# A change to a kernel

A Trainium2 kernel in raw Bass. Each change is traced through the code before it is run; then its result is given, and at the end why.

## The inputs

From the reference program:

~~~python
kernel_name = 'mk_xattn_ffn_d2_seqx_r8_28faa9'
~~~

The reference program's inputs, by name, type and shape:

~~~text
x: float32 [4, 512, 128]
ctx_1024: float32 [4, 77, 128]
mask_BxSxS2_ik0: int32 [4, 512, 77]
L0_xattn_fm_w: float32 [8, 8]
L0_xattn_fm_b: float32 [8]
L0_xattn_fc_w: float32 [128, 256]
L0_xattn_fc_b: float32 [128]
L0_ffn_gate_W: float32 [128, 8]
L0_ffn_W1: float32 [8, 128, 64]
L0_ffn_b1: float32 [8, 64]
L0_ffn_W2: float32 [8, 64, 128]
L0_ffn_b2: float32 [8, 128]
L0_ffn_Ws1: float32 [128, 64]
L0_ffn_bs1: float32 [64]
L0_ffn_Ws2: float32 [64, 128]
L0_ffn_bs2: float32 [128]
L0_ffn_route_scale: float32 []
L1_xattn_Wq: float32 [128, 128]
L1_xattn_bq: float32 [128]
L1_xattn_Wk: float32 [128, 128]
L1_xattn_bk: float32 [128]
L1_xattn_Wv: float32 [128, 128]
L1_xattn_bv: float32 [128]
L1_xattn_Wo: float32 [128, 128]
L1_xattn_bo: float32 [128]
L1_ffn_gate_w: float32 [8, 128]
L1_ffn_gate_up_w: float32 [8, 1024, 128]
L1_ffn_down_w: float32 [8, 128, 512]
~~~

## The kernel

This version passes the check below. Parts that the changes do not touch are left out, as marked.

~~~python
from contextlib import ExitStack
import concourse.bass as bass
from concourse import mybir
F32 = mybir.dt.float32
F32R = mybir.dt.float32r
BF16 = mybir.dt.bfloat16
I32 = mybir.dt.int32
ALU = mybir.AluOpType
ACT = mybir.ActivationFunctionType
AX = mybir.AxisListType
P = 128
NB, SEQ, D = 4, 512, 128
NI = SEQ // P
KEYS = 77
HEADS, HD, FD = 16, 8, 16
GH = 4
NG = HEADS // GH
GK = GH * KEYS
R = P // GH
E0, H0 = 8, 64
E1, F1 = 8, 512
NT = NB * NI
CH = 2
ROWS = NT * P
NBLK = CH * NT + E1 - 1
EPS = 1e-5
BIG = 3.0e38
SCALE = float(D) ** -0.5
UNUSED = -1.0e4
RING = 4
STEPS = NB * NG
def maxima(G, part):
    if part == 2:
        return [(NB - 1, n) for n in range(NI)] if G == 2 * NG - 1 else []
    if G < 2 * NG:
        b, n = G // NG + 1, NI * (G % NG) + 2 * part
    elif G < 3 * NG - 1:
        b, n = NB - 1, NI * (G % NG + 1) + 2 * part
    else:
        return []
    return [(b, n), (b, n + 1)]
TURN_MAX = {NG - 1: 1, 2 * NG - 1: 2, 3 * NG - 2: 3}
TURN_KEYS = {2: 1, NG: 2, 2 * NG + 1: 3}
TURN_XN = {1: 2, NG + 1: 3}
EARLY = 2
ACT_APPLY = ((3, 0), (3, 1))
GR = 32
FC_ROW = 3 * E0 + 1
BR = 3 * GR
HOT_POOL = range(22, 26)
HOT_ACT = range(26, 32)
AHEAD = 2
ACT_Y = 1
RING_D = 4
HOT_ORDER = [0, 1, 2, 3, 4, 5, 6, 7, 22, 23, 26, 8, 9, 27, 10, 11, 12, 24, 28, 13, 14, 29, 15, 16, 25, 17, 18, 30, 19, 20, 31, 21]
XR = 4
UNROLL = 8
PACK = 6
LOOP0 = 4
LOOP1 = LOOP0 + (NBLK - 1 - LOOP0) // UNROLL * UNROLL
LAST_Y = NBLK - 3
def two_layer_kernel(nc, A, out):
    with ExitStack() as ctx:
        def sem(name):
            return ctx.enter_context(nc.semaphore(name))
        def sb(name, shape, dt=F32, at=ctx):
            return at.enter_context(nc.sbuf_tensor(name, shape, dt))
        ps = ctx.enter_context(nc.psum_tensor("ps", [P, 8, 512], F32))
        bank = [ps[:, i, :] for i in range(8)]
# ... lines 70 to 132 left out
        KT = sb("KT", [P, NB * KEYS], at=l0)
        VT = sb("VT", [P, NB * KEYS], at=l0)
# ... lines 135 to 150 left out
        hh = sb("hh", [P, 2, F1])
        hhT = sb("hhT", [P, 2, 4, P])
        xg = sb("xg", [P, XR, D])
        xghi = sb("xghi", [P, 2, P], F32R)
        xglo = sb("xglo", [P, 2, P], F32R)
        yb = sb("yb", [P, 2, D])
        yl = sb("yl", [P, 3, D])
        m_kq = sb("m_kq", [1, NBLK * E1])
        scm = sb("scm", [P, 2, NI])
# ... lines 160 to 165 left out
        uphi = sb("uphi", [P, E1 * 2 * F1], F32R)
        dnT = sb("dnT", [P, E1 * F1])
        onehot = sb("onehot", [P, CH, NT, E1])
        wgt = sb("wgt", [P, CH, NT])
# ... lines 170 to 172 left out
        before = sb("before", [P, E1, E1])
# ... lines 174 to 203 left out
        xn_dram = nc.dram_tensor("xn_dram", (ROWS, D), F32, kind="Internal").ap()
        y_dram = nc.dram_tensor("y_dram", (CH * ROWS + NBLK * P, D), F32, kind="Internal").ap()
        XT3 = (5, 0, 5, 0)
        def load_sem(name):
            return sem("ld_" + name)
# ... lines 209 to 233 left out
        dve_cnt, pe_rank, dve_hot, pe_inv, dve_idx = (sem(n) for n in ("dve_cnt", "pe_rank", "dve_hot", "pe_inv", "dve_idx"))
        pe_xg, dve_xg, pe_up, act_gl, dve_h, pe_hT, act_hT, pe_y1, dve_y1 = (
            sem(n) for n in ("pe_xg", "dve_xg", "pe_up", "act_gl", "dve_h", "pe_hT", "act_hT", "pe_y1", "dve_y1"))
        pool_last = sem("pool_last")
        act_bhot, dve_first = sem("act_bhot"), sem("dve_first")
# ... lines 239 to 243 left out
        y_loaded = [[sem(f"y_loaded{c}{b}") for b in range(NB)] for c in range(CH)]
        act_y, act_y1, dve_y, dve_out = sem("act_y"), sem("act_y1"), sem("dve_y"), sem("dve_out")
        x_dram = A["x"].rearrange("b (p i) d -> b p i d", p=P)
        out_dram = out.rearrange("b (p i) d -> b p i d", p=P)
# ... lines 248 to 250 left out
        def row(name):
            return A[name].rearrange("(a n) -> a n", a=1)
        def col(name):
            return A[name].rearrange("(n a) -> n a", a=1)
        def everywhere(name, n=P):
            return A[name].partition_broadcast(n)
        block = ctx.enter_context(nc.Block())
        N_SMALL = 8
        @block.sync
        def _(sp):
# ... lines 261 to 276 left out
            def up_weights(e):
                sp.dma_start(uplo[:, 2 * F1 * e:2 * F1 * (e + 1)].bitcast(F32), A["up"][e]).then_inc(ld_up[e], 16)
# ... lines 279 to 290 left out
            for e in range(E1):
                sp.dma_start(dnT[:, e * F1:(e + 1) * F1], A["down"][e]).then_inc(ld_dn[e], 16)
            for b in range(NB):
                sp.wait_ge(xn2_ready[1][b], NI)
# ... lines 295 to 308 left out
        def wide(ap, *shape):
            return ap.to_broadcast(list(shape))
        @block.gpsimd
        def _(g):
            link = [0]
            def ordered(ins):
                link[0] += 1
                ins.then_inc(pool_const, 1)
                g.wait_ge(pool_const, link[0])
            def band(t, pattern, mult, width, base=0):
                ordered(g.affine_select(out=t, in_=t, compare_op=ALU.is_ge, fill=0.0, base=base,
                                        pattern=pattern, channel_multiplier=mult))
                ordered(g.affine_select(out=t, in_=t, compare_op=ALU.is_ge, fill=0.0, base=width - 1 - base,
                                        pattern=[[-s, n] for s, n in pattern], channel_multiplier=-mult))
            def layernorm_rstd(k, b):
                g.wait_ge(dve_mv, k * NB + b + 1)
                ordered(g.tensor_scalar(rstd[:, b, :], mv[:, b, :, 1], EPS, None, ALU.add))
                power = g.tensor_tensor(rstd[:, b, :], rstd[:, b, :], neghalf[:, :], ALU.pow)
                if (k, b) in ACT_APPLY:
                    ordered(power)
                    ordered(g.tensor_scalar(nmean[:, :], mv[:, b, :, 0], -1.0, None, ALU.mult))
                    g.tensor_tensor(nmr[:, k - 2, b, :], nmean[:, :], rstd[:, b, :], ALU.mult).then_inc(pool_rstd, 1)
                else:
                    power.then_inc(pool_rstd, 1)
# ... lines 333 to 338 left out
            def spread_keys(b, g0, g1):
                n = g1 - g0
                g.tensor_tensor(kb[:, b, g0:g1, :].bitcast(F32R).rearrange("p g (j k) -> p g j k", j=GH),
                                wide(kst[:, g0:g1, b * KEYS:(b + 1) * KEYS].unsqueeze(2), P, n, GH, KEYS),
                                wide(maskJ[:, :].unsqueeze(1).unsqueeze(3), P, n, GH, KEYS), ALU.mult).then_inc(pool_kb, 1)
            def round_queries(b, q):
                if b >= 2:
                    g.wait_ge(pe_max, HEADS * (b - 1))
                g.wait_ge(act_qs, NG * b + q + 1)
                g.tensor_copy(qh[:, b % 2, q, :], qs[:, b, q, :]).then_inc(pool_qh, 1)
# ... lines 349 to 401 left out
            def const(t, value=None, **iota):
                if value is not None:
                    ordered(g.memset(t, value))
                else:
                    ordered(g.iota(t, allow_small_or_imprecise_dtypes=True, **iota))
# ... lines 407 to 428 left out
            def gather(k):
                if k >= XR:
                    g.wait_ge(pe_xg, k - XR + 1)
                g.indirect_dma_start(xg[:, k % XR, :], None, xn_dram,
                                     bass.IndirectOffsetOnAxis(ap=src_row[:, k:k + 1], axis=0)).then_inc(gathered[k % XR], 16)
            def scatter(k):
                if k >= LAST_Y:
                    g.wait_ge(act_y1, k - LAST_Y + 1)
                else:
                    g.wait_ge(dve_y1, k + 1)
                g.indirect_dma_start(y_dram, bass.IndirectOffsetOnAxis(ap=dst_row[:, k:k + 1], axis=0),
                                     yl[:, k - LAST_Y, :] if k >= LAST_Y else yb[:, k % 2, :], None).then_inc(scattered[k % 2], 16)
            g.wait_ge(dve_posf, 1)
            for n in HOT_POOL:
# ... lines 443 to 456 left out
        def _(v):
            link = [0]
            routed = [0]
            def step(ins):
                if routed[0]:
                    routed[0] += 1
                    ins.then_inc(dve_route, 1)
                else:
                    link[0] += 1
                    ins.then_inc(dve_link, 1)
            def settle():
                if routed[0] > 1:
                    v.wait_ge(dve_route, routed[0] - 1)
                else:
                    v.wait_ge(dve_link, link[0])
            def layernorm_stats(b):
                for i in range(NI):
                    step(v.bn_stats(stats[:, b, i, :], x[:, b, i, :]))
                settle()
                for i in range(NI):
                    ins = v.bn_aggr(mv[:, b, i, :], stats[:, b, i, :])
                    if i < NI - 1:
                        step(ins)
                settle()
                ins.then_inc(dve_mv, 1)
            def layernorm_apply(k, b):
                v.wait_ge(pool_rstd, k * NB + b + 1)
                for i in range(NI):
                    v.tensor_scalar(xn[:, b, i, :], x[:, b, i, :], mv[:, b, i, 0:1], rstd[:, b, i:i + 1],
                                    ALU.subtract, ALU.mult).then_inc(dve_xn if k < 2 else xn2_ready[k - 2][b], 1)
            def first_best(t0, t1, src, best, onehot_):
                t, n = slice(t0, t1), t1 - t0
                def w(i):
                    return wide(r_m[:, i, t].unsqueeze(2), P, n, E0)
# ... lines 491 to 500 left out
            def second_best(t0, t1):
                t = slice(t0, t1)
                step(v.scalar_tensor_tensor(out=r_a[:, t, :], in0=r_o1[:, t, :], scalar=-BIG, in1=r_s[:, t, :],
                                            op0=ALU.mult, op1=ALU.add))
                settle()
                first_best(t0, t1, r_a, 2, r_o2)
            def best_weights(t0, t1):
                m, t = r_m, slice(t0, t1)
                step(v.tensor_tensor(m[:, 4, t], m[:, 0, t], m[:, 2, t], ALU.add))
                settle()
                step(v.reciprocal(m[:, 5, t], m[:, 4, t]))
                settle()
                step(v.tensor_tensor(m[:, 0, t], m[:, 0, t], m[:, 5, t], ALU.mult))
                step(v.tensor_tensor(m[:, 2, t], m[:, 2, t], m[:, 5, t], ALU.mult))
                settle()
            def max_of(b, n):
                g, i = divmod(n, NI)
                v.wait_ge(pe_max, HEADS * b + n + 1)
                if n == 0 and b >= 2:
                    v.wait_ge(pe_nmT, NG + b - 2)
                v.tensor_reduce(mx[:, b % 2, i, GH * g:GH * g + GH],
                                bank[4 + n % 2][:, 0:GK].rearrange("p (j k) -> p j k", j=GH), AX.X, ALU.max).then_inc(dve_max, 1)
# ... lines 523 to 533 left out
            def fold(n):
                v.wait_ge(pe_fold, n + 1)
                if n < 2:
                    v.tensor_scalar((KT, VT)[n][:, :], bank[4][:, 0:NB * KEYS], bqkv[:, 1 + n:2 + n], None, ALU.add).then_inc(dve_fold, 1)
                elif n < 4:
                    v.tensor_copy((keyA, keyc)[n - 2][:, :], bank[4][:, 0:NB * KEYS]).then_inc(dve_fold, 1)
                else:
                    v.wait_ge(ld_small, 16 * N_SMALL)
                    v.tensor_tensor(Vo[:, :, 0:D], bank[4][0:KEYS, :].rearrange("k (b d) -> k b d", b=NB),
                                    wide(bo[0:KEYS, :].unsqueeze(1), KEYS, NB, D), ALU.add).then_inc(dve_fold, 1)
            def gate_scores(part, t0, t1):
                t = slice(t0, t1)
                v.wait_ge(act_lg, part + 1)
                step(v.tensor_scalar(r_s[:, t, :], r_s[:, t, :], 1.0, None, ALU.add))
                settle()
                step(v.reciprocal(r_s[:, t, :], r_s[:, t, :]))
                settle()
                step(v.tensor_scalar(r_s[:, t, :], r_s[:, t, :], route_scale[:, 0:1], None, ALU.mult))
                settle()
# ... lines 553 to 569 left out
            def attention_out(b):
                v.wait_ge(pe_fc, b + 1)
                v.tensor_tensor(x[:, b, :, :].rearrange("p i d -> p (i d)"), bank[0 if b == NB - 2 else 7],
                                x[:, b, :, :].rearrange("p i d -> p (i d)"), ALU.add).then_inc(dve_x, 1)
                v.wait_ge(dve_x, b + 1)
                layernorm_stats(b)
# ... lines 576 to 617 left out
            def copy_gates(b):
                v.wait_ge(pe_gT, b + 1)
                v.tensor_copy(gT3[:, b, :], bank[7 if b >= 2 else 5].bitcast(BF16)[0:BR, 0:SEQ]).then_inc(dve_gT, 1)
            def gated(b, c):
                n = 4 * b + c
                if c == 0 and b >= 2:
                    v.wait_ge(pe_y, b - 1)
                v.wait_ge(act_h, 5 * b + c + 1)
                v.wait_ge(pe_G, n + 1)
                v.tensor_tensor(hg[:, b % 2, c, :], hraw[:, n % 2, :], bank[3 + n % 2], ALU.mult).then_inc(dve_hg, 1)
            def moe_out(b):
                v.wait_ge(pe_y, b + 1)
                xs = x[:, b, :, :].rearrange("p (a i) d -> p a (i d)", a=2)
                v.tensor_tensor(xs, ps[:, 5:7, 0:2 * D], xs, ALU.add).then_inc(dve_x, 1)
                v.wait_ge(dve_x, NB + b + 1)
                layernorm_stats(b)
            def low_weights(e):
                cols = slice(2 * F1 * e, 2 * F1 * (e + 1))
                v.wait_ge(act_hi, e + 1)
                v.tensor_tensor(uplo[:, cols], uplo[:, cols].bitcast(F32), uphi[:, cols].bitcast(F32), ALU.subtract)\
                    .then_inc(dve_lo, 1)
# ... lines 639 to 679 left out
            def softmax_shift(b):
                v.wait_ge(pe_s1, b + 1)
                if b >= 2:
                    v.wait_ge(act_s1, NI * (b - 1))
                step(v.tensor_reduce(scm[:, b % 2, :], bank[1 + b % 2][:, 0:NI * KEYS].rearrange("p (i k) -> p i k", i=NI),
                                     AX.X, ALU.max))
                settle()
                v.tensor_scalar(shift[:, b % 2, :], scm[:, b % 2, :], -BIG / 2, -SCALE, ALU.max, ALU.mult).then_inc(dve_s1, 1)
# ... lines 688 to 725 left out
            def chosen(src, onehot_):
                step(v.scalar_tensor_tensor(out=r_b[:, :, :], in0=src, scalar=0.0, in1=iota8[:, :, :],
                                            op0=ALU.is_equal, op1=ALU.mult))
                settle()
                step(v.tensor_reduce(r_m[:, 1, :], r_b[:, :, :], AX.X, ALU.max))
                settle()
                step(v.tensor_tensor(onehot_[:, :, :], r_b[:, :, :], wide(r_m[:, 1, :].unsqueeze(2), P, NT, E1), ALU.is_equal))
                settle()
            chosen(r_a[:, :, :], r_o1)
            step(v.scalar_tensor_tensor(out=r_a[:, :, :], in0=r_o1[:, :, :], scalar=-BIG, in1=r_a[:, :, :],
                                        op0=ALU.mult, op1=ALU.add))
            settle()
            v.tensor_reduce(r_m[:, 2, :], r_a[:, :, :], AX.X, ALU.max).then_inc(dve_g, 1)
            v.wait_ge(dve_g, EARLY + 2)
            step(v.tensor_tensor(r_s[:, :, :], r_a[:, :, :], wide(r_m[:, 2, :].unsqueeze(2), P, NT, E1), ALU.subtract))
            settle()
            chosen(r_s[:, :, :], r_o2)
            v.tensor_tensor(cnt[:, 0:NT, :], r_o1[:, :, :], r_o2[:, :, :], ALU.add).then_inc(dve_cnt, 1)
            step(v.tensor_copy(onehot[:, 0, :, :], r_o1[:, :, :]))
            step(v.tensor_copy(onehot[:, 1, :, :], r_o2[:, :, :]))
            v.wait_ge(act_lg, EARLY + 2)
            step(v.tensor_scalar(r_m[:, 4, :], r_m[:, 3, :], 1.0, None, ALU.add))
            settle()
            step(v.reciprocal(wgt[:, 0, :], r_m[:, 4, :]))
            settle()
            step(v.tensor_tensor(wgt[:, 1, :], r_m[:, 3, :], wgt[:, 0, :], ALU.mult))
            rank = bank[6][:, 0:(NT + 1) * E1].rearrange("p (t e) -> p t e", e=E1)
            v.wait_ge(pool_pad, 1)
            v.wait_ge(pe_rank, 1)
            step(v.tensor_scalar(m_ni[:, 0, :], rank[:, NT, :], float(P - 1), None, ALU.add))
            settle()
            step(v.tensor_scalar(m_ni[:, 1, :], m_ni[:, 0, :], 7, None, ALU.logical_shift_right))
            settle()
            step(v.tensor_tensor(m_lt[:, :, :], wide(m_ni[:, 1, :].unsqueeze(1), P, E1, E1), before[:, :, :], ALU.mult))
            settle()
            step(v.tensor_reduce(m_bb[:, :], m_lt[:, :, :], AX.X, ALU.add))
            settle()
            step(v.tensor_tensor(m_ce[:, :], m_bb[:, :], m_ni[:, 1, :], ALU.add))
            step(v.scalar_tensor_tensor(out=m_at[:, :, :], in0=wide(m_bb[:, :].unsqueeze(1), P, NT, E1), scalar=float(P),
                                        in1=rank[:, 0:NT, :], op0=ALU.mult, op1=ALU.add))
            settle()
            step(v.tensor_tensor(m_pe[:, :, :, :], onehot[:, :, :, :], wide(m_at[:, :, :].unsqueeze(1), P, CH, NT, E1), ALU.mult))
            settle()
            step(v.tensor_reduce(m_pos[:, :].rearrange("p (c t) -> p c t", c=CH), m_pe[:, :, :, :], AX.X, ALU.add))
            settle()
            step(v.tensor_copy(m_posi[:, 0, :], m_pos[:, :]))
            settle()
            step(v.tensor_scalar(m_posi[:, 1, :], m_posi[:, 0, :], P - 1, None, ALU.bitwise_and))
            step(v.tensor_scalar(m_posi[:, 2, :], m_posi[:, 0, :], 7, None, ALU.logical_shift_right))
            settle()
            v.tensor_copy(m_posf[:, :], m_posi[:, 1, :]).then_inc(dve_posf, 1)
            step(v.tensor_copy(m_blk[:, :], m_posi[:, 2, :]))
            settle()
            v.tensor_tensor(b_one[:, :, :], wide(m_blk[:, :].unsqueeze(2), P, CH * NT, NBLK),
                            wide(iota_kb[:, :].unsqueeze(1), P, CH * NT, NBLK), ALU.is_equal).then_inc(dve_bhot, 1)
            v.wait_ge(dve_posf, 1)
            for n in range(HOT_POOL[0]):
                v.tensor_scalar(r_hot[:, n, :], iota_r[:, :], m_posf[:, n:n + 1], 2.0 ** n / 64,
                                ALU.is_equal, ALU.mult).then_inc(dve_rhot, 1)
            step(v.tensor_tensor(m_k[:, :, :], wide(m_ce[0:1, :].unsqueeze(1), 1, NBLK, E1),
                                 wide(iota_k[0:1, :].unsqueeze(2), 1, NBLK, E1), ALU.is_le))
            settle()
            step(v.tensor_reduce(m_kf[:, :], m_k[:, :, :], AX.X, ALU.add))
            v.wait_ge(pe_inv, 1)
            found = bank[5][:, 0:NBLK]
            bits = found.bitcast(I32)
            high, low, dhigh, dlow = (row_i[:, i, :] for i in range(4))
            step(v.tensor_scalar(high, bits, 12, (P - 1) * NT, ALU.logical_shift_right, ALU.bitwise_and))
            step(v.tensor_scalar(low, bits, 23, NT - 1, ALU.logical_shift_right, ALU.bitwise_and))
            settle()
            v.tensor_tensor(src_row[:, :], high, low, ALU.bitwise_or).then_inc(dve_src, 1)
            settle()
            step(v.tensor_scalar(m_kf[:, :], m_kf[:, :], float(E1 - 1), None, ALU.min))
            settle()
            v.tensor_copy(blk_e[:, :], m_kf[:, :]).then_inc(dve_first, 1)
            step(v.tensor_copy(used[:, :], m_ce[0:1, E1 - 1:E1]))
            end = NBLK - PACK + 3
            body = slice(LOOP0, end)
            step(v.tensor_copy(m_pack[:, body], m_kf[:, LOOP0 - 2:end - 2]))
            for j in range(1, PACK):
                settle()
                step(v.scalar_tensor_tensor(out=m_pack[:, body], in0=m_kf[:, LOOP0 - 2 + j:end - 2 + j],
                                            scalar=float(E1 ** j), in1=m_pack[:, body], op0=ALU.mult, op1=ALU.add))
            settle()
            v.tensor_copy(blk_es[:, body], m_pack[:, body]).then_inc(dve_hot, 1)
            step(v.tensor_scalar(dhigh, bits, 11, (P - 1) * CH * NT, ALU.logical_shift_right, ALU.bitwise_and))
            step(v.tensor_scalar(dlow, bits, 23, CH * NT - 1, ALU.logical_shift_right, ALU.bitwise_and))
            step(v.scalar_tensor_tensor(out=row_f[:, :], in0=found, scalar=0.0, in1=pad_row[:, :], op0=ALU.is_equal, op1=ALU.mult))
            settle()
            step(v.tensor_tensor(dhigh, dhigh, dlow, ALU.bitwise_or))
            settle()
            v.tensor_tensor(dst_row[:, :], dhigh, row_f[:, :], ALU.add).then_inc(dve_idx, 1)
            def split_xg(k, s):
                v.wait_ge(pe_xg, k + 1)
                v.tensor_copy(xghi[:, s, :], bank[7][:, 0:P]).then_inc(dve_xg, 1)
                v.wait_ge(dve_xg, 2 * k + 1)
                v.tensor_tensor(xglo[:, s, :], bank[7][:, 0:P], xghi[:, s, :].bitcast(F32), ALU.subtract).then_inc(dve_xg, 1)
            def gate_up(k, s, first=False):
                v.wait_ge(act_gl, k + 1)
                if not first:
                    v.wait_ge(pe_hT, k - 1)
                v.tensor_tensor(hh[:, s, :], gl[:, s, :], bank[2 + s], ALU.mult).then_inc(dve_h, 1)
            def copy_y(k, s, first=False):
                v.wait_ge(pe_y1, k + 1)
                if not first:
                    v.wait_ge(scattered[s], 8 * k - 8 * s)
                v.tensor_copy(yb[:, s, :], bank[6][:, 0:D]).then_inc(dve_y1, 1)
            def block_step(k, s, first=False):
                split_xg(k + 1, 1 - s)
                copy_y(k - 2, s, first)
                gate_up(k, s)
            split_xg(0, 0)
            for k in range(2):
                split_xg(k + 1, 1 - k)
                gate_up(k, k, first=True)
            for k in range(2, LOOP0):
                block_step(k, k % 2, first=True)
            with v.Fori(LOOP0, LOOP1, UNROLL) as k0:
                for j in range(UNROLL):
                    block_step(k0 + j, j % 2)
            for k in range(LOOP1, NBLK - 1):
                block_step(k, k % 2)
            gate_up(NBLK - 1, (NBLK - 1) % 2)
            def first_rows(b):
                v.wait_ge(y_loaded[0][b], 16)
                for i in range(NI):
                    v.scalar_tensor_tensor(out=x[:, b, i, :], in0=yc[0][:, b, i, :], scalar=wgt[:, 0, b * NI + i:b * NI + i + 1],
                                           in1=x[:, b, i, :], op0=ALU.mult, op1=ALU.add).then_inc(dve_y, 1)
            for b in range(ACT_Y):
                first_rows(b)
                v.wait_ge(dve_y, (b + 1) * NI)
                v.wait_ge(y_loaded[1][b], 16)
                for i in range(NI):
                    ins = v.scalar_tensor_tensor(out=x[:, b, i, :], in0=yc[1][:, b, i, :],
                                                 scalar=wgt[:, 1, b * NI + i:b * NI + i + 1],
                                                 in1=x[:, b, i, :], op0=ALU.mult, op1=ALU.add)
                    if i < NI - 1:
                        step(ins)
                settle()
                ins.then_inc(dve_out, 1)
            for b in range(ACT_Y, NB):
                first_rows(b)
                if b == ACT_Y:
                    v.wait_ge(pool_last, 1)
            for b in range(ACT_Y, NB):
                v.wait_ge(dve_y, (b + 1) * NI)
                v.wait_ge(act_y, (b - ACT_Y + 1) * NI)
                v.tensor_tensor(x[:, b, :, :], x[:, b, :, :], yc[1][:, b, :, :], ALU.add).then_inc(dve_out, 1)
        @block.scalar
        def _(s):
            def copy_xT(k, b, src):
                s.wait_ge(pe_xT, k * NB + b + 1)
                s.activation(xnT[:, b, :], src, ACT.Copy).then_inc(xT_ready, 1)
            s.wait_ge(ld_l0, 16)
            s.activation(warm[:, 0:1], fmb, ACT.Exp)
            s.wait_ge(dve_bz, 1)
            s.wait_ge(pe_kz, 1)
            def keys(g):
                s.activation(kst[:, g, 0:NB * KEYS], bank[3 + g][:, 0:NB * KEYS], ACT.Exp, bias=bz[:, 0:1], scale=sgn)\
                    .then_inc(act_kst, 1)
            def copy_vx(b):
                s.wait_ge(pe_vt, b + 1)
                s.activation(Vx[0:KEYS, b, :], bank[6 if b == 0 else 7][0:KEYS, :], ACT.Copy).then_inc(act_vx, 1)
            def queries(b, g0, n):
                s.wait_ge(pe_z, b + 1)
                s.activation(qs[:, b, g0:g0 + n, :], ps[:, g0:g0 + n, :], ACT.Exp, bias=bz[:, 0:1], scale=sgn).then_inc(act_qs, n)
            def copy_mT0(g):
                s.wait_ge(pe_nmT, g + 1)
                if g >= 2:
                    s.wait_ge(shifted[0][g - 2], 16)
                s.activation(mT[0:GH, g % 2, :], bank[7][0:GH, :], ACT.Copy, scale=-1.0).then_inc(act_mT, 1)
            def copy_mT(b):
                s.wait_ge(pe_nmT, NG + b)
                if b <= 2:
                    s.wait_ge(shifted[0][NG - 1 if b == 1 else NG - 2], 16)
                s.activation(mT[:, b % 2, :], bank[4][0:HEADS, :], ACT.Copy, scale=-1.0).then_inc(act_mT, 1)
            def copy_oT(G):
                s.wait_ge(pe_av, G + 1)
                if G >= 2:
                    s.wait_ge(pe_T, G - 1)
                s.activation(oT[:, G % 2, :], bank[6], ACT.Copy).then_inc(act_oT, 1)
            def copy_onT(b, pair):
                s.wait_ge(pe_onT, b * NI + 2 * pair + 2)
                s.activation(onT[:, 2 * pair:2 * pair + 2, :, :].rearrange("p i a t -> p (i a t)"),
                             bank[7], ACT.Copy).then_inc(act_onT, 2)
            for g in range(NG - 1):
                keys(g)
            copy_xT(0, 0, bank[0])
            keys(NG - 1)
            for g in range(NG):
                queries(0, g, 1)
            copy_mT0(0)
            copy_xT(0, 1, bank[6])
            queries(1, 0, 2)
            queries(1, 2, 2)
            copy_mT0(1)
            s.wait_ge(pool_zero, 1)
            copy_vx(0)
            s.wait_ge(dve_zero, 1)
            def gate_exp(part, t0, t1):
                s.wait_ge(pe_lg, part + 1)
                s.activation(r_s[:, t0:t1, :],
                             bank[5 if part < EARLY else 0][:, t0 * E0:t1 * E0].rearrange("p (i e) -> p i e", i=t1 - t0),
                             ACT.Exp, scale=-1.0).then_inc(act_lg, 1)
            for G in range(STEPS):
                b, g = divmod(G, NG)
                turned = g == NG - 1 and b + 2 < NB
                if turned:
                    queries(b + 2, 0, 2)
                    queries(b + 2, 2, 2)
                    copy_oT(G - 1)
                    copy_mT(b + 1)
                if G < STEPS:
                    for h in range(2):
                        p = 2 * G + h
                        if p == RING // 2:
# ... lines 942 to 967 left out
            def high_weights(e):
                cols = slice(2 * F1 * e, 2 * F1 * (e + 1))
                s.wait_ge(ld_up[e], 16)
                s.activation(uphi[:, cols], uplo[:, cols].bitcast(F32), ACT.Copy).then_inc(act_hi, 1)
            def gelu0(b, c):
                n = 5 * b + c
                s.wait_ge(pe_h, n + 1)
                if c < 4:
                    m = 4 * b + c
                    if m >= 2:
                        s.wait_ge(dve_hg, m - 1)
                    s.activation(hraw[:, m % 2, :], bank[1 + n % 2], ACT.Gelu, bias=b1[:, c:c + 1]).then_inc(act_h, 1)
                else:
                    if b >= 2:
                        s.wait_ge(pe_y, b - 1)
                    s.activation(hs[:, b % 2, :], bank[1 + n % 2][:, 0:SEQ // 2], ACT.Gelu, bias=bs1[:, 0:1]).then_inc(act_h, 1)
            for b in range(NB):
                for c in range(5):
                    gelu0(b, c)
                    if b == 0 and c == 0:
                        copy_oT(STEPS - 1)
                    if b == 0 and c in (2, 3):
                        copy_onT(NB - 1, c - 2)
                    if b == 1 and c in (0, 1):
                        copy_xT(1, EARLY + c, bank[0])
                    if b == 1 and c == 4:
                        gate_exp(EARLY, EARLY * NI, NT)
                if b < NB - 1:
                    high_weights(2 * b)
                    high_weights(2 * b + 1)
            def softmax_exp(b):
                s.wait_ge(dve_s1, b + 1)
                for i in range(NI):
                    s.activation(pr[:, b, i, :], bank[1 + b % 2][:, i * KEYS:(i + 1) * KEYS], ACT.Exp,
                                 bias=shift[:, b % 2, i:i + 1], scale=SCALE).then_inc(act_s1, 1)
            def normalised(k, b):
                s.wait_ge(pool_rstd, k * NB + b + 1)
                for i in range(NI):
                    s.activation(xn[:, b, i, :], x[:, b, i, :], ACT.Identity, bias=nmr[:, k - 2, b, i:i + 1],
                                 scale=rstd[:, b, i:i + 1]).then_inc(xn2_ready[k - 2][b], 1)
            def copy_probs(b):
                s.wait_ge(pe_pT, b + 1)
                if b >= 2:
                    s.wait_ge(pe_o1, b - 1)
                s.activation(prT[:, b % 2, :], bank[3][0:KEYS, :], ACT.Copy).then_inc(act_pT, 1)
            copy_xT(2, 0, bank[0])
            high_weights(6)
            copy_xT(2, 1, bank[0])
            high_weights(7)
            softmax_exp(0)
            copy_probs(0)
            copy_xT(2, 2, bank[0])
            softmax_exp(1)
            copy_probs(1)
            copy_xT(2, 3, bank[0])
            softmax_exp(2)
            copy_probs(2)
            softmax_exp(3)
            copy_probs(3)
            normalised(3, 0)
            normalised(3, 1)
            copy_xT(3, 0, bank[XT3[0]])
            copy_xT(3, 1, bank[XT3[1]])
            copy_xT(3, 2, bank[XT3[2]])
            copy_xT(3, 3, bank[XT3[3]])
            s.wait_ge(dve_g, EARLY + 2)
            s.activation(r_m[:, 3, :], r_m[:, 2, :], ACT.Exp).then_inc(act_lg, 1)
            def distance(i):
                n = HOT_ACT[i]
                if i >= RING_D:
                    s.wait_ge(act_rhot, i - RING_D + 1)
                s.activation(dist[:, i % RING_D, :], iota_r[:, :], ACT.Square, bias=m_posf[:, n:n + 1], scale=-1.0).then_inc(act_dist, 1)
            def hot_rows(i):
                n = HOT_ACT[i]
                s.wait_ge(act_dist, i + 1)
                s.activation(r_hot[:, n, :], dist[:, i % RING_D, :], ACT.Relu, bias=token[:, n:n + 1], scale=minus[:, n:n + 1])\
                    .then_inc(act_rhot, 1)
            s.wait_ge(pool_pad, 1)
            s.wait_ge(dve_posf, 1)
            for i in range(len(HOT_ACT) + AHEAD):
                if i < len(HOT_ACT):
                    distance(i)
                if i == AHEAD + 1:
                    s.wait_ge(dve_bhot, 1)
                    s.activation(b_hot[:, :, :], b_one[:, :, :], ACT.Copy, scale=pcol[:, 0:1]).then_inc(act_bhot, 1)
                if i >= AHEAD:
                    hot_rows(i - AHEAD)
            def gelu(k, s_, first=False):
                s.wait_ge(pe_up, k + 1)
                if not first:
                    s.wait_ge(dve_h, k - 1)
                s.activation(gl[:, s_, :], bank[s_], ACT.Gelu).then_inc(act_gl, 1)
            def copy_hT(k, s_, first=False):
                s.wait_ge(pe_hT, k + 1)
                if not first:
                    s.wait_ge(pe_y1, k - 1)
                s.activation(hhT[:, s_, :, :].rearrange("p c t -> p (c t)"), bank[4], ACT.Copy).then_inc(act_hT, 1)
            gelu(0, 0, first=True)
            for k in range(1, LOOP0):
                gelu(k, k % 2, first=k < 2)
                copy_hT(k - 1, (k - 1) % 2, first=k < 3)
            with s.Fori(LOOP0, LOOP1, UNROLL) as k0:
                for j in range(UNROLL):
                    gelu(k0 + j, j % 2)
                    copy_hT(k0 + j - 1, 1 - j % 2)
            def last_y(k):
                s.wait_ge(pe_y1, k + 1)
                s.activation(yl[:, k - LAST_Y, :], bank[6][:, 0:D], ACT.Copy).then_inc(act_y1, 1)
            for k in range(LOOP1, NBLK):
                gelu(k, k % 2)
                copy_hT(k - 1, (k - 1) % 2)
            last_y(LAST_Y)
            copy_hT(NBLK - 1, (NBLK - 1) % 2)
            for k in range(LAST_Y + 1, NBLK):
                last_y(k)
            s.wait_ge(dve_idx, 1)
            for b in range(ACT_Y, NB):
                s.wait_ge(y_loaded[1][b], 16)
                for i in range(NI):
                    s.activation(yc[1][:, b, i, :], yc[1][:, b, i, :], ACT.Copy,
                                 scale=wgt[:, 1, b * NI + i:b * NI + i + 1]).then_inc(act_y, 1)
        @block.tensor
        def _(pe):
            def mm(out_, lhsT, rhs, start=True, stop=True):
                return pe.matmul(out_, lhsT, rhs, start=start, stop=stop, skip_group_check=True)
            def transpose_xn(k, b, dst, fills=0):
                for i in range(NI):
                    if 0 < i <= fills:
                        mm(bank[3], identb[:, :], wide(identb[:, :].unsqueeze(1), P, 4, P))
                    if k < 2:
                        pe.wait_ge(dve_xn, (k * NB + b) * NI + i + 1)
                    else:
                        pe.wait_ge(xn2_ready[k - 2][b], i + 1)
                    ins = pe.transpose(dst[:, i * P:(i + 1) * P], xn[:, b, i, :], ident[:, :])
                ins.then_inc(pe_xT, 1)
            def spread(src, cols, n, bank0):
                for g in range(NG):
                    ins = mm(bank[bank0 + g][:, 0:n], Wz[R * g:R * g + R, :], src[R * g:R * g + R, cols])
                return ins
            def turn_keys(b, dst):
                for g in range(NG):
                    ins = pe.transpose(dst[0:KEYS, g * P:(g + 1) * P], kst[:, g, b * KEYS:(b + 1) * KEYS], ident[:, :])
                ins.then_inc(pe_vt, 1)
            def queries(b):
                pe.wait_ge(xT_ready, b + 1)
                if b == 1:
                    pe.wait_ge(act_qs, NG)
                elif b >= 2:
                    pe.wait_ge(act_ex, 2 * (NG * (b - 2) + 3))
                spread(xnT[:, b, :], slice(0, SEQ), SEQ, 0).then_inc(pe_z, 1)
            def fill(n, to=7):
                for _ in range(n):
                    mm(bank[to], identb[:, :], wide(identb[:, :].unsqueeze(1), P, 4, P))
            def max_job(b, n):
                g, i = divmod(n, NI)
                k = HEADS * b + n
                if b == 0 and i == 0:
                    pe.wait_ge(pool_kb, g + 1)
                elif n == 0:
                    pe.wait_ge(pool_kb, NG + b)
                if n == 0 and b >= 2:
                    pe.wait_ge(act_mT, NG + b - 1)
                if i == 0:
                    pe.wait_ge(pool_qh, NG * b + g + 1)
                if k >= 2:
                    pe.wait_ge(dve_max, k - 1)
                mm(bank[4 + n % 2][:, 0:GK], qh[:, b % 2, g, i * P:(i + 1) * P], kb[:, b, g, :]).then_inc(pe_max, 1)
            def turn_max0(g):
                pe.wait_ge(dve_max, NI * (g + 1))
                if g >= 1:
                    pe.wait_ge(act_mT, g)
                for i in range(NI):
                    ins = pe.transpose(bank[7][0:GH, i * P:(i + 1) * P], mx[:, 0, i, GH * g:GH * g + GH], ident[:, :])
                ins.then_inc(pe_nmT, 1)
            def turn_max(b):
                pe.wait_ge(dve_max, HEADS * (b + 1))
                for i in range(NI):
                    ins = pe.transpose(bank[4][0:HEADS, i * P:(i + 1) * P], mx[:, b % 2, i, :], ident[:, :])
                ins.then_inc(pe_nmT, 1)
            def scores(G):
                b, g = divmod(G, NG)
                pe.wait_ge(shifted[b % 2][g], 16 * (b // 2 + 1))
                if G == 0:
                    pe.wait_ge(act_qs, NG * 2)
                elif g == NG - 1 and b + 2 < NB:
                    pe.wait_ge(act_qs, NG * (b + 3))
                else:
                    pe.wait_ge(act_ex, 2 * G)
                for j in range(GH):
                    rows = slice(R * j, R * j + R)
                    ins = mm(bank[j], kst[rows, g, b * KEYS:b * KEYS + P], qs[rows, b, g, :])
                    if j % 2:
                        ins.then_inc(pe_sc, 1)
            def values(G):
                b, g = divmod(G, NG)
                pe.wait_ge(act_ex, 2 * G + 2)
                if g == 0:
                    pe.wait_ge(act_vx, b + 1)
                if G >= 1:
                    pe.wait_ge(act_oT, G)
                for j in range(GH):
                    ins = mm(bank[6][R * j:R * j + R, :], Vx[:, b, g * P + R * j:g * P + R * j + R],
                             ex[:, (2 * G + j // 2) % RING, j % 2, :])
                ins.then_inc(pe_av, 1)
            def turn_values(G):
                b, g = divmod(G + 2, NG)
                pe.wait_ge(act_oT, G + 1)
                if G >= 1:
                    pe.wait_ge(dve_on, G)
                if G + 1 in TURN_KEYS:
                    pe.wait_ge(act_vx, TURN_KEYS[G + 1] + 1)
                if G + 1 in TURN_XN:
                    pe.wait_ge(xT_ready, TURN_XN[G + 1] + 1)
# ... lines 1181 to 1189 left out
            def turn_on(b, pair, dst):
                for i in range(2):
                    for a in range(2):
                        at = (2 * i + a) * P
                        ins = pe.transpose(dst[:, at:at + P], on[:, b % 2, 2 * pair + i, a * P:(a + 1) * P], ident[:, :])
                ins.then_inc(pe_onT, 2)
            def project(b, dst):
                pe.wait_ge(ld_w, 16)
                pe.wait_ge(pool_bias, 1)
                pe.wait_ge(act_onT, (b + 1) * NI)
                for i in range(NI):
                    for a in range(2):
                        mm(dst[:, i * D:(i + 1) * D], onT[:, i, a, :], fcT[:, a, :], a == 0, False)
                    ins = mm(dst[:, i * D:(i + 1) * D], wide(onecol[:, 0:1], BR, P), b2s[:, :], False, True)
                ins.then_inc(pe_fc, 1)
            def gate_logits(b, last, dst):
                pe.wait_ge(ld_small, 16 * N_SMALL)
                pe.wait_ge(xT_ready, NB + b + 1)
                for i in range(NI):
                    at = (b * NI + i) * E0
                    ins = mm(dst[:, at:at + E0], xnT[:, b, i * P:(i + 1) * P], gate0)
                if last:
                    ins.then_inc(pe_lg, 1)
            def fold(n):
# ... lines 1214 to 1339 left out
            def spread_gates(b, c):
                m = 4 * b + c
                if c == 0:
                    pe.wait_ge(dve_gT, b + 1)
                if m == 1:
                    pe.wait_ge(dve_fold, NG + 1)
                if m >= 2:
                    pe.wait_ge(dve_hg, m - 1)
                mm(bank[3 + m % 2], selG[:, c, :], gT3[:, b, :]).then_inc(pe_G, 1)
# ... lines 1349 to 1419 left out
            def mask1(b):
                pe.wait_ge(pool_mask, 1)
                if b < 2:
                    pe.wait_ge(act_h, 5 * NB)
                else:
                    pe.wait_ge(act_s1, NI * (b - 1))
                mm(bank[1 + b % 2][:, 0:NI * KEYS], ident[:, :], maskb[:, b, :], True, False)
            def scores1(b):
                pe.wait_ge(xT_ready, 2 * NB + b + 1)
                for i in range(NI):
                    o = bank[1 + b % 2][:, i * KEYS:(i + 1) * KEYS]
                    ins = mm(o, xnT[:, b, i * P:(i + 1) * P], keyA[:, b * KEYS:(b + 1) * KEYS], False, True)
                ins.then_inc(pe_s1, 1)
            def turn_xn2(b):
                pe.wait_ge(xT_ready, 2 * NB + b)
                transpose_xn(2, b, bank[0])
            def turn_probs(b):
                pe.wait_ge(act_s1, NI * (b + 1))
                if b >= 1:
                    pe.wait_ge(act_pT, b)
                else:
                    pe.wait_ge(dve_hg, 4 * NB)
                for i in range(NI):
                    ins = pe.transpose(bank[3][0:KEYS, i * P:(i + 1) * P], pr[:, b, i, :], ident[:, :])
                ins.then_inc(pe_pT, 1)
            def values1(b):
                pe.wait_ge(act_pT, b + 1)
                pe.wait_ge(pool_mask, 1)
                pe.wait_ge(dve_x, 2 * NB + b)
                for t in range(NI):
                    pair, i = divmod(t, 2)
                    ins = mm(bank[6 + pair][:, i * (D + 1):(i + 1) * (D + 1)],
                             prT[:, b % 2, t * P:(t + 1) * P], Vo[:, b, :])
                ins.then_inc(pe_o1, 1)
            def turn_xn3(b, n=0):
                if b >= 2:
                    pe.wait_ge(xT_ready, 3 * NB + b - 1)
                transpose_xn(3, b, bank[XT3[b]], n)
            def expert_logits(b):
                pe.wait_ge(xT_ready, 3 * NB + b + 1)
                for i in range(NI):
                    at = (b * NI + i) * E1
                    ins = mm(bank[4][:, at:at + E1], xnT[:, b, i * P:(i + 1) * P], gate1)
                if b == NB - 1:
                    ins.then_inc(pe_lg, 1)
            mask1(0)
            scores1(0)
            mask1(1)
            turn_xn2(1)
            moe_out(NB - 1)
            scores1(1)
            turn_probs(0)
            turn_xn2(2)
            values1(0)
            mask1(2)
            scores1(2)
            turn_probs(1)
            mask1(3)
            turn_xn2(3)
            values1(1)
            scores1(3)
            fill(2, to=4)
            turn_probs(2)
            fill(2, to=4)
            values1(2)
            turn_probs(3)
            fill(3, to=4)
            values1(3)
            fill(2, to=4)
            turn_xn3(0)
            fill(3, to=4)
            turn_xn3(1)
            expert_logits(0)
            fill(2, to=3)
            turn_xn3(2, 2)
            expert_logits(1)
            turn_xn3(3, 2)
            fill(1, to=3)
            expert_logits(2)
            fill(1, to=3)
            expert_logits(3)
            fill(3, to=3)
            pe.wait_ge(dve_x, 3 * NB)
            pe.wait_ge(pool_pad, 1)
            for n in range(2, 10, 2):
                pe.wait_ge(dve_route, n)
                fill(2, to=3)
            pe.wait_ge(dve_cnt, 1)
            rank = bank[6][:, 0:(NT + 1) * E1]
            mm(rank, lower[:, :], cnt[:, :, :].rearrange("p t e -> p (t e)"), True, False)
            for t in range(NT):
                left = NT - t
                ins = mm(rank[:, (t + 1) * E1:].rearrange("p (t e) -> p t e", e=E1), onesb[:, :],
                         wide(cnt[:, t:t + 1, :], P, left, E1), False, t == NT - 1)
            ins.then_inc(pe_rank, 1)
            for n in range(17, 27, 2):
                pe.wait_ge(dve_route, n)
                fill(2, to=3)
            fill(3, to=3)
            pe.wait_ge(act_bhot, 1)
            for n in HOT_ORDER:
                if n in HOT_ACT:
                    pe.wait_ge(act_rhot, n - HOT_ACT[0] + 1)
                elif n in HOT_POOL:
                    pe.wait_ge(pool_rhot, n - HOT_POOL[0] + 1)
                else:
                    pe.wait_ge(dve_rhot, n + 1)
                ins = mm(bank[5][:, 0:NBLK], r_hot[:, n, :], b_hot[:, n, :], n == HOT_ORDER[0], n == HOT_ORDER[-1])
                if n in HOT_ORDER[7:-6:4]:
                    fill(1, to=3)
            ins.then_inc(pe_inv, 1)
            fill(3, to=3)
            pe.wait_ge(dve_src, 1)
            fill(3, to=3)
            def turn_xg(k, r, first=False):
                pe.wait_ge(gathered[r], (k - r) * (16 // XR) + 16)
                if not first:
                    pe.wait_ge(dve_xg, 2 * k)
                pe.transpose(bank[7][:, 0:P], xg[:, r, :], ident[:, :]).then_inc(pe_xg, 1)
            def experts(k):
                packed = pe.value_load(blk_es[0:1, bass.ds(k, 1)], min_val=0, max_val=E1 ** PACK - 1)
                return [((packed // E1 ** j) % E1) * F1 for j in range(PACK)]
            def up(k, s, e, first=False):
                pe.wait_ge(dve_xg, 2 * k + 2)
                if not first:
                    pe.wait_ge(dve_h, k - 1)
                for a in range(2):
                    o = bank[2 * a + s]
                    cols = bass.ds(e * 2 + a * F1, F1)
                    mm(o, xghi[:, s, :], uphi[:, cols], True, False)
                    mm(o, xghi[:, s, :], uplo[:, cols], False, False)
                    ins = mm(o, xglo[:, s, :], uphi[:, cols], False, True)
                ins.then_inc(pe_up, 1)
            def turn_h(k, s, first=False):
                pe.wait_ge(dve_h, k + 1)
                if not first:
                    pe.wait_ge(act_hT, k)
                for c in range(4):
                    ins = pe.transpose(bank[4][:, c * P:(c + 1) * P], hh[:, s, c * P:(c + 1) * P], ident[:, :])
                ins.then_inc(pe_hT, 1)
            def down(k, s, e, first=False, drained=0):
                pe.wait_ge(act_hT, k + 1)
                if drained:
                    pe.wait_ge(act_y1, drained)
                elif not first:
                    pe.wait_ge(dve_y1, k)
                for c in range(4):
                    ins = mm(bank[6][:, 0:D], hhT[:, s, c, :], dnT[:, bass.ds(e + c * P, P)], c == 0, c == 3)
                ins.then_inc(pe_y1, 1)
            def block_step(k, j, e, e2, first=False):
                s = j % 2
                up(k, s, e)
                turn_xg(k + 1, (j + 1) % XR)
                down(k - 2, s, e2, first)
                turn_h(k - 1, 1 - s)
            pe.wait_ge(dve_lo, E1)
            for e in range(E1):
                pe.wait_ge(ld_dn[e], 16)
            pe.wait_ge(dve_first, 1)
            e = [pe.value_load(blk_e[0:1, k:k + 1], min_val=0, max_val=E1 - 1) * F1 for k in range(2)]
            fill(3, to=3)
            pe.wait_ge(dve_hot, 1)
            e += experts(LOOP0)
            fill(2, to=3)
            turn_xg(0, 0, first=True)
            pe.wait_ge(dve_xg, 1)
            cols = [bass.ds(e[0] * 2 + a * F1, F1) for a in range(2)]
            mm(bank[0], xghi[:, 0, :], uphi[:, cols[0]], True, False)
            mm(bank[0], xghi[:, 0, :], uplo[:, cols[0]], False, False)
            pe.wait_ge(dve_xg, 2)
            mm(bank[0], xglo[:, 0, :], uphi[:, cols[0]], False, True)
            turn_xg(1, 1)
            mm(bank[2], xghi[:, 0, :], uphi[:, cols[1]], True, False)
            mm(bank[2], xghi[:, 0, :], uplo[:, cols[1]], False, False)
            mm(bank[2], xglo[:, 0, :], uphi[:, cols[1]], False, True).then_inc(pe_up, 1)
            turn_xg(2, 2)
            up(1, 1, e[1], first=True)
            turn_h(0, 0, first=True)
            for k in range(2, LOOP0):
                block_step(k, k, e[k], e[k - 2], first=k == 2)
            with pe.Fori(LOOP0, LOOP1, UNROLL) as k0:
                e = []
                for j in range(UNROLL + 2):
                    if j % PACK == 0:
                        columns = experts(k0 + j)
                    e.append(pe.snap(columns[j % PACK]))
                    if j >= 2:
                        block_step(k0 + j - 2, LOOP0 + j - 2, e[j], e[j - 2])
            last = NBLK - 1
            e = experts(last - PACK + 3)
            for k in range(LOOP1, last):
                block_step(k, k, e[k - last - 1], e[k - last - 3])
            up(last, last % 2, e[-1])
            turn_h(last - 1, 1 - last % 2)
            down(last - 2, last % 2, e[-3])
            turn_h(last, last % 2)
            down(last - 1, 1 - last % 2, e[-2], drained=1)
            down(last, last % 2, e[-1], drained=2)
_INS = ["x", "ctx_1024", "mask_BxSxS2_ik0", "L0_ffn_Ws2", "L0_ffn_bs1", "L0_ffn_route_scale", "L1_xattn_bo"]
def _packed(a):
    import numpy as _np
    fm_w, fm_b = a["L0_xattn_fm_w"], a["L0_xattn_fm_b"]
    pack0 = _np.zeros((NG, GH, HD, P + 2 + GH), _np.float32)
    for j in range(GH):
        for u in range(2):
            pack0[:, j, :, R * j + u * HD:R * j + u * HD + HD] = fm_w.T
    pack0 = pack0.reshape(P, P + 2 + GH)
    for j in range(GH):
        for u in range(2):
            rows = slice(R * j + u * HD, R * j + u * HD + HD)
            pack0[rows, P] = fm_b
            pack0[rows, P + 1] = (1.0, -1.0)[u]
            pack0[rows, P + 2 + j] = 1.0
        pack0[R * j + FD + 1:R * j + R, P] = UNUSED
        pack0[R * j + FD + 1:R * j + R, P + 1] = 1.0
    pack1 = _np.concatenate([
        a["L0_ffn_W1"].transpose(1, 0, 2).reshape(D, E0 * H0), a["L0_ffn_Ws1"], a["L0_ffn_gate_W"],
        a["L0_ffn_W2"].reshape(4, P, D).transpose(1, 0, 2).reshape(P, 4 * D), a["L0_ffn_b1"].reshape(4, P).T], axis=1)
    pack2 = _np.concatenate([
        a["L1_xattn_Wq"], a["L1_xattn_Wk"].T, a["L1_xattn_Wv"].T, a["L1_xattn_Wo"].T,
        a["L0_xattn_fc_w"].T.reshape(2, P, D).transpose(1, 0, 2).reshape(P, 2 * D), a["L1_ffn_gate_w"].T,
        a["L1_xattn_bq"][:, None], a["L1_xattn_bk"][:, None], a["L1_xattn_bv"][:, None]], axis=1)
    pack3 = _np.zeros((3, GR, D), _np.float32)
    for t in range(3):
        pack3[:, t * E0:t * E0 + E0] = a["L0_ffn_b2"]
    pack3[:, FC_ROW - 1] = a["L0_ffn_bs2"]
    pack3[:, FC_ROW] = a["L0_xattn_fc_b"]
    up = a["L1_ffn_gate_up_w"].transpose(0, 2, 1)
    down = a["L1_ffn_down_w"].transpose(0, 2, 1).reshape(E1, 4, P, D).transpose(0, 2, 1, 3).reshape(E1, P, 4 * D)
    return {"up": up, "down": down, "pack0": pack0, "pack1": pack1, "pack2": pack2, "pack3": pack3.reshape(3 * GR, D)}
def kernel(**inputs):
    import numpy as _np
    import concourse.bacc as _bacc
    from concourse import mybir as _mybir
    from concourse.bass_utils import run_bass_kernel_spmd as _run
    nc = _bacc.Bacc("TRN2", target_bir_lowering=False, num_devices=1)
    arrays, aps = {}, {}
    given = {name: _np.asarray(a) for name, a in inputs.items()}
    laid = {name: given[name] for name in _INS}
    laid["ctx_1024"] = given["ctx_1024"].transpose(2, 0, 1).reshape(D, NB * KEYS)
    laid.update(_packed(given))
    for name, a in laid.items():
        a = _np.ascontiguousarray(a)
        if a.ndim == 0:
            a = a.reshape(1)
        arrays[f"in_{name}_dram"] = a
        aps[name] = nc.dram_tensor(f"in_{name}_dram", a.shape, _mybir.dt.from_np(a.dtype), kind="ExternalInput").ap()
    out = nc.dram_tensor("out_0_dram", (NB, SEQ, D), F32, kind="ExternalOutput").ap()
    two_layer_kernel(nc, aps, out)
    r = _run(nc, [arrays], core_ids=[0])
    return r.results[0]["out_0_dram"]
~~~

## The check

Each version is built for the chip and then run in the instruction-level simulator with its race detector on. The run must end, and the outputs must be finite and agree with the reference within bounds. A version can fail by a data race, a semaphore race, a deadlock, NaN or inf, wrong values, a read of memory that it has not written, or a refusal by the build. The simulator fills memory that was never written with NaN and refuses most reads of bytes that still belong to an earlier tile.

## Change 1, to the kernel above

~~~diff
--- before.py
+++ after.py
@@ -829,11 +829,11 @@
                 v.wait_ge(pe_y1, k + 1)
                 if not first:
                     v.wait_ge(scattered[s], 8 * k - 8 * s)
-                v.tensor_copy(yb[:, s, :], bank[6][:, 0:D]).then_inc(dve_y1, 1)
+                v.tensor_copy(yb[:, s, :], bank[6 - s][:, 0:D]).then_inc(dve_y1, 1)
             def block_step(k, s, first=False):
                 split_xg(k + 1, 1 - s)
+                gate_up(k, s)
                 copy_y(k - 2, s, first)
-                gate_up(k, s)
             split_xg(0, 0)
             for k in range(2):
                 split_xg(k + 1, 1 - k)
@@ -1072,7 +1072,7 @@
                     copy_hT(k0 + j - 1, 1 - j % 2)
             def last_y(k):
                 s.wait_ge(pe_y1, k + 1)
-                s.activation(yl[:, k - LAST_Y, :], bank[6][:, 0:D], ACT.Copy).then_inc(act_y1, 1)
+                s.activation(yl[:, k - LAST_Y, :], bank[6 - k % 2][:, 0:D], ACT.Copy).then_inc(act_y1, 1)
             for k in range(LOOP1, NBLK):
                 gelu(k, k % 2)
                 copy_hT(k - 1, (k - 1) % 2)
@@ -1562,9 +1562,9 @@
                 if drained:
                     pe.wait_ge(act_y1, drained)
                 elif not first:
-                    pe.wait_ge(dve_y1, k)
+                    pe.wait_ge(dve_y1, k - 1)
                 for c in range(4):
-                    ins = mm(bank[6][:, 0:D], hhT[:, s, c, :], dnT[:, bass.ds(e + c * P, P)], c == 0, c == 3)
+                    ins = mm(bank[6 - s][:, 0:D], hhT[:, s, c, :], dnT[:, bass.ds(e + c * P, P)], c == 0, c == 3)
                 ins.then_inc(pe_y1, 1)
             def block_step(k, j, e, e2, first=False):
                 s = j % 2
@@ -1613,8 +1613,8 @@
             turn_h(last - 1, 1 - last % 2)
             down(last - 2, last % 2, e[-3])
             turn_h(last, last % 2)
-            down(last - 1, 1 - last % 2, e[-2], drained=1)
-            down(last, last % 2, e[-1], drained=2)
+            down(last - 1, 1 - last % 2, e[-2])
+            down(last, last % 2, e[-1], drained=1)
 _INS = ["x", "ctx_1024", "mask_BxSxS2_ik0", "L0_ffn_Ws2", "L0_ffn_bs1", "L0_ffn_route_scale", "L1_xattn_bo"]
 def _packed(a):
     import numpy as _np
~~~

### Trace

1. The hunks, in order.
   - DVE `copy_y` reads `bank[6 - s]` instead of bank 6.
   - DVE `block_step` now runs `split_xg`, `gate_up`, `copy_y`.
   - ACT `last_y` reads `bank[6 - k % 2]`.
   - PE `down` waits `dve_y1 >= k-1` instead of `k`, and writes `bank[6 - s]`.
   - The tail `down(last-1)` drops `drained=1`, and `down(last)` takes `drained=1` instead of 2.

2. Constants: NBLK = 2*16+7 = 39, LOOP0 = 4, LOOP1 = 4+(34//8)*8 = 36, LAST_Y = 36, last = 38.

3. Do writer and reader name the same bank? PE `down(k - 2, s, e2, first)` has s = j%2. In the loop j is `LOOP0 + j - 2` and k0 is 4, 12, 20 or 28, so s equals the parity of k. DVE `copy_y(k - 2, s, first)` has the same parity.
   - k=2: down(0) and copy_y(0) use bank 6.
   - k=3: down(1) and copy_y(1) use bank 5.
   - k=21: block 19 uses bank 5 on both sides.
   - Tail: down(36, 0) uses 6, down(37, 1) uses 5, down(38, 0) uses 6. `last_y` gives 6, 5, 6.

   All s are Python integers, so the bank index is static. They agree.

4. Is bank 5 free? In the expert phase `up` uses `bank[2 * a + s]` (0 to 3), `turn_h` uses bank 4, `turn_xg` bank 7 and `fill` bank 3. The last earlier use is `found = bank[5][:, 0:NBLK]`, read last by `dhigh`, `dlow` and `row_f`. Each is stepped, and the following `settle()` waits for them before `dst_row` is written; `split_xg(0, 0)` comes after that. down(1) waits `act_hT >= 2`, which needs pe_hT 2, which needs dve_h 2, produced by a `gate_up` after those settles. The reads are complete before bank 5 is written. The `pe_inv` group ended earlier on PE, and `c == 0` starts a fresh group that clears the bank's bits; the Trainium skill's PSUM page says a first matmul with that flag overwrites. No other group is open in bank 5 then.

5. Does the weaker wait cover bank reuse? down(k) overwrites the bank of block k-2. Its copy is increment number k-1 of `dve_y1`, exactly `pe.wait_ge(dve_y1, k - 1)`.
   - down(0): first, no wait. Bank 6 held `rank`, whose DVE readers settled long before.
   - down(1): waits 0, with fresh bank 5 as in step 4. A zero threshold is met at once.
   - down(2) (k0=4): waits 1, copy_y(0) done.
   - down(19): waits 18, copies 0 to 17 done.
   - down(36): waits 35, copy_y(34) done. down(37): waits 36, copy_y(35) done, and DVE makes exactly 36 copies, 0 to 35.
   - down(38): `act_y1 >= 1`, last_y(36) done, the last reader of bank 6.

   A copy in bank 6 may now run beside matmuls in bank 5; the PSUM page restricts engines per bank and quadrant, so different banks do not collide.

6. Did anything else lean on the old `dve_y1` wait? hhT[s] is overwritten by `copy_hT(k)`, which waits `pe_y1 >= k-1`, so down(k-2) is complete. For k=38 that is 37, down(36). Bank 4 is protected by `act_hT >= k` in `turn_h`. `scatter(k)` still waits `dve_y1 >= k+1` or `act_y1`, so yb and yl are written first.

7. Did anything lean on copy_y preceding gate_up? A wait on `dve_h` protects gl and banks 2 and 3: up(k) waits k-1, gelu(k) waits k-1. None touches yb or banks 5 and 6. `gate_up` keeps `act_gl >= k+1` and `pe_hT >= k-1`. The two DVE instructions share no bytes, so no same-engine wait is missing. yb[s] reuse: copy_y(2) waits scattered[0] >= 16, copy_y(3) waits scattered[1] >= 16, copy_y(35) waits 272 = 17 scatters (1 to 33). Same as needed.

8. Can the swap form a cycle? At step k, gate_up(k) needs gelu(k), which needs up(k), and pe_hT k-1 from PE step k-1. up(k) needs split_xg(k) and gate_up(k-2), both earlier. PE down(k-2) in step k needs copy_y(k-4) from DVE step k-2 and copy_hT(k-2). turn_h(k-1) needs gate_up(k-1). None needs copy_y(k-2) of the same step. The Pool gather/scatter sequence is partly left out; visible `gather(k)` waits `pe_xg`. gate_up(k) needs block k's gather only, and split_xg(k+1), needing gather k+1, already preceded copy_y(k-2). The swap adds no gather dependency.

9. Tail. PE runs up(38), turn_h(37), down(36), turn_h(38), down(37), down(38). ACT runs last_y(36) (pe_y1 37), copy_hT(38) (pe_hT 39, pe_y1 37), last_y(37), last_y(38). turn_h(38) needs gate_up(38), which needs pe_hT 37 from turn_h(36). down(37) needs act_hT 38, down(38) needs act_hT 39 and act_y1 1. Every wait is reachable, and removing `drained=2` only frees PE.

10. Semaphore values: `dve_y1`, `act_y1` and `pe_y1` each still have a single incrementing engine, in order, with unchanged counts. No wait gained an alternative source.

11. Forecast: the change is a consistent double buffering of the down output. The riskiest access is down(k) overwriting the alternate bank, closed by `pe.wait_ge(dve_y1, k - 1)` and at the end by `drained=1`; bank 5's first reuse is closed by the settle before `dst_row`. A pass is expected.

Verdict before the run: it passes the check (chance of passing: 94 in 100).

### Result

The version passed the check. It also gave the right result on a Trainium2 chip.

## Why change 1 passed

A near version failed with a data race:

~~~text
PsumBankConflict: PSUM bank conflict (core 0): PE WRITE(ps) and the earlier DVE READ(ps) both use PSUM bank 6, partitions 0-31, and nothing orders them: the earlier instruction is DVE instruction #514 and engine PE is only synchronized with DVE instructions through #512.
Prior Instruction I-1594 : DVE TensorCopy wait:S[pe_y1]>=1 out=[dt.float32@yb_set:[[256, 128], [1, 128]]] in=[dt.float32@ps_set+3072:[[4096, 128], [1, 128]]]  update:S[dve_y1]++1
[cut]
~~~

From that version to this one:

~~~diff
--- before.py
+++ after.py
@@ -830,5 +830,5 @@
                 if not first:
                     v.wait_ge(scattered[s], 8 * k - 8 * s)
-                v.tensor_copy(yb[:, s, :], bank[6][:, s * D:(s + 1) * D]).then_inc(dve_y1, 1)
+                v.tensor_copy(yb[:, s, :], bank[6 - s][:, 0:D]).then_inc(dve_y1, 1)
             def block_step(k, s, first=False):
                 split_xg(k + 1, 1 - s)
@@ -1073,5 +1073,5 @@
             def last_y(k):
                 s.wait_ge(pe_y1, k + 1)
-                s.activation(yl[:, k - LAST_Y, :], bank[6][:, k % 2 * D:(k % 2 + 1) * D], ACT.Copy).then_inc(act_y1, 1)
+                s.activation(yl[:, k - LAST_Y, :], bank[6 - k % 2][:, 0:D], ACT.Copy).then_inc(act_y1, 1)
             for k in range(LOOP1, NBLK):
                 gelu(k, k % 2)
@@ -1565,5 +1565,5 @@
                     pe.wait_ge(dve_y1, k - 1)
                 for c in range(4):
-                    ins = mm(bank[6][:, s * D:(s + 1) * D], hhT[:, s, c, :], dnT[:, bass.ds(e + c * P, P)], c == 0, c == 3)
+                    ins = mm(bank[6 - s][:, 0:D], hhT[:, s, c, :], dnT[:, bass.ds(e + c * P, P)], c == 0, c == 3)
                 ins.then_inc(pe_y1, 1)
             def block_step(k, j, e, e2, first=False):
~~~

The weakest place is `pe.wait_ge(dve_y1, k - 1)`: it lets down(k) start while the copy of block k-1 is still unfinished. That is safe only because `bank[6 - s]` gives neighbouring blocks different banks, and copy number k-1 is the one of block k-2, the last reader of the bank being overwritten. At down(1) the wait is for 0, so nothing orders it after copy_y(0). At the tail, down(38) is held by `drained=1`, the copy last_y(36).

The near version had the same wait but put both blocks in bank 6, as column halves `s * D`. Its message names a PE write and the DVE read that waits for `S[pe_y1]>=1`, which is copy_y(0). The PE write is likely down(1): PE is synchronised through #512, likely the second half of split_xg(3), while #514 is the copy. Disjoint columns do not help. The deciding rule is the Trainium skill's PSUM page: two engines on one bank and quadrant collide whatever the addresses. The message applies the same rule. Bank 5 avoids it, and its old reads of `found` are finished by the `settle()` before `dst_row`. The DVE reorder is safe too, since `gate_up` shares no bytes with `copy_y` and nothing it waits for needs the `copy_y` of the same step.

The trace in hindsight. The forecast was right. Step 5 decided it: it matched each wait with the copy of block k-2 and noted that banks 6 and 5 may be used at once. Step 4 closed the reuse of bank 5, and steps 8 and 9 the swapped DVE order and the tail. The recounts hold: 36 DVE copies, 272 = 17 scatters, 35 for down(36), and `act_y1 >= 1` for down(38). Step 8 set aside the partly omitted Pool sequence and argued from the visible `gather`; the clean run settles that there is no deadlock in it. The near run confirms the bank rule that step 5 used. The chip's right result shows that this version works there; the near version on a chip was not run.

To carry over. When a wait for a PSUM buffer is loosened by one block to double-buffer it, check that the two buffers lie in different banks, not in different columns of one, and that the count still names the last reader of the reused bank.
